# A change to a kernel

A Trainium2 kernel in raw Bass. Each change is traced through the code before it is run; then its result is given, and at the end why.

## The inputs

From the reference program:

~~~python
kernel_name = 'mk_seq_postln_d1_jaxref_r8_d1e1ea'
~~~

The reference program's inputs, by name, type and shape:

~~~text
L0_attn_x: float32 [2, 1024, 256]
L0_attn_wq_w: float32 [256, 256]
L0_attn_wq_b: float32 [256]
L0_attn_wk_w: float32 [64, 256]
L0_attn_wk_b: float32 [64]
L0_attn_wv_w: float32 [64, 256]
L0_attn_wv_b: float32 [64]
L0_attn_cp_w: float32 [256, 256]
L0_attn_cp_b: float32 [256]
L0_ffn_gate_w: float32 [16, 256]
L0_ffn_gate_b: float32 [16]
L0_ffn_w1_shared: float32 [256, 176]
L0_ffn_w2_shared: float32 [176, 256]
L0_ffn_w3_shared: float32 [256, 176]
L0_ffn_w1_routed: float32 [16, 256, 176]
L0_ffn_w2_routed: float32 [16, 176, 256]
L0_ffn_w3_routed: float32 [16, 256, 176]
~~~

## The kernel

This version passes the check below. Parts that the changes do not touch are left out, as marked.

~~~python
from contextlib import ExitStack
import concourse.bass as bass
import numpy as np
from concourse import mybir
F32 = mybir.dt.float32
F32R = mybir.dt.float32r
BF16 = mybir.dt.bfloat16
U16 = mybir.dt.uint16
U32 = mybir.dt.uint32
ALU = mybir.AluOpType
ACT = mybir.ActivationFunctionType
AX_X = mybir.AxisListType.X
P = 128
B, T, C = 2, 1024, 256
NH, G = 16, 4
# ... lines 16 to 18 left out
KC = C // P
TT = T // P
HALF = 512
NHALF = T // HALF
TH = HALF // P
NE, HID, TOPK = 16, 176, 4
# ... lines 25 to 39 left out
assert NHALF * NKV == TT
# ... lines 41 to 43 left out
NT = B * TT
NX = NE + 1
KA, KB, KB2 = P, HID - P, 64
REG = B * T + P
META = 3 * TOPK
ROW = C + META
# ... lines 50 to 63 stand in the diff
    if q:
        return [(i, (h,), c, HALF, c0) for i in range(TH, TT) for h in range(G) for c0, c in ((0, HALF), (HALF, (i + 1) * P - HALF))]
    units = [(0, (0, 1, 2, 3), P, P, 0)] + [(1, (h, h + 1), 2 * P, 2 * P, 0) for h in (0, 2)]
    units += [(i, (h,), (i + 1) * P, HALF, 0) for i in (2, 3) for h in range(G)]
# ... lines 68 to 80 left out
        for lag, name in ((0, "yT"), (1, "cp"), (2, "ln"), (3, "x1T")):
# ... lines 82 to 85 left out
S_KINDS = ("proj", "v", "smax", "norm", "cp", "gate", "rank", "list")
T_KINDS = ("wT", "xT", "st", "mrow", "yT", "x1T")
# ... lines 88 to 106 left out
    if kind in ("st", "pv"):
# ... lines 108 to 117 left out
    after = {("wA", 0, 3): [("evac", 0)]}
# ... lines 119 to 135 left out
        kind = item[0]
# ... lines 137 to 208 left out
        if kind in S_KINDS and len(rings["S"]) >= 4:
            at_ = max(at_, rings["S"][-4])
        if kind in T_KINDS and len(rings["T"]) >= 3:
# ... lines 212 to 217 left out
        kind = item[0]
        if kind in ("split", "evac", "ln"):
# ... lines 220 to 222 left out
        if kind in ("kload", "qload"):
# ... lines 224 to 226 left out
        kind = item[0]
# ... lines 228 to 236 left out
        if kind in T_KINDS:
            rings["T"].append(end + HOP)
        if kind in S_KINDS:
            rings["S"].append(end + HOP)
        end += HOP
        if kind in ("split", "cp") or kind == "st" and item[3] == G - 1 and exp_steps(HEADGROUPS[item[1]][1])[item[2]][2]:
# ... lines 243 to 250 left out
        elif kind in ("kload", "qload"):
# ... lines 252 to 256 left out
        elif kind in ("ln", "gate"):
# ... lines 258 to 263 left out
        at_, item = scatters.pop(0)
# ... lines 265 to 334 left out
        item = streams[rank][at[rank]]
# ... lines 336 to 347 left out
        for item in seq[state[2]:]:
# ... lines 349 to 351 left out
        for to, v in zip((background, parts, lows, scatters), state[5]):
# ... lines 353 to 377 left out
LASTU = [("wU", s) for s in range(10, NX)]
def rows_steps():
# ... lines 380 to 386 stand in the diff
    return steps
# ... lines 388 to 394 stand in the diff
    return {item: n + 1 for n, item in enumerate(i for i in SEQ + LATE if i[0] in kinds)}
S_NO, T_NO = count(*S_KINDS), count(*T_KINDS)
LAST_NORM = [i for i in SEQ if i[0] == "norm"][-1]
BEFORE_LATE = {"S": sum(i[0] in S_KINDS for i in SEQ), "T": sum(i[0] in T_KINDS for i in SEQ)}
PV_NO, EVAC_NO = count("pv"), count("evac")
# ... lines 400 to 407 stand in the diff
QAT = (1, 2, 0)
BOUNDED = "counted on the chip from 16 experts and 80 tiles"
WORDER = [i[1:] for i in SEQ if i[0] == "wsplit"]
AORDER = [u for u in WORDER if u[0] != "wB"]
BORDER = [u for u in WORDER if u[0] == "wB"]
def attention_moe(nc, x, wq_w, wq_b, wk_w, wk_b, wv_w, wv_b, cp_w, cp_b, gate_w, gate_b,
# ... lines 414 to 418 left out
    with ctx:
        def sem(name):
            return ctx.enter_context(nc.semaphore(name))
        def pb(name, shape, dt=F32, stack=ctx):
            return stack.enter_context(nc.psum_tensor(name, shape, dt))
        place = [BASE]
        def sb(name, shape, dt=F32):
            width = 2 if dt is BF16 else 4
            size = -(-int(np.prod(shape[1:])) * width // 32) * 32
            t = nc.alloc_sbuf_tensor_at(name, shape, dt, offset=place[0])
            place[0] += size
            assert place[0] <= TOP, name
            return t
        ident = sb("ident", [P, P])
# ... lines 433 to 440 left out
        gwT = sb("gwT", [P, KC, NE])
# ... lines 442 to 449 left out
        lg = sb("lg", [P, TH, NE])
# ... lines 451 to 471 left out
        st1 = sb("st1", [P, 6])
        mv1 = sb("mv1", [P, 3, 2])
        ve1 = sb("ve1", [P, 3, 1])
        rs1 = sb("rs1", [P, 3, 1])
# ... lines 476 to 479 left out
        st2 = sb("st2", [P, 2, 6])
        mv2 = sb("mv2", [P, NSHP, 2, 2])
        ve2 = sb("ve2", [P, NSHP, 2])
        rs2 = sb("rs2", [P, NSHP, 2])
        sh2 = sb("sh2", [P, NSHP, 2])
        work = place[0]
        xh = sb("xh", [P, 2, 2, KC, P], F32R)
        xl = sb("xl", [P, 2, 2, KC, P], F32R)
        h1 = sb("h1", [P, 2, HID])
        z = sb("z", [P, 2, HID])
        t_ = sb("t", [P, 2, HID])
# ... lines 491 to 500 stand in the diff
        wB = sb("wB", [P, NX, C], F32R)
        wU = sb("wU", [P, NX, 2, KC, 2 * HID], F32R)
        place[0] = at_wA
        wA_raw = sb("wA_raw", [P, NX, 2, C])
        wB_raw = sb("wB_raw", [P, NX, C])
        wU_raw = sb("wU_raw", [P, NX, 2, KC, 2 * HID])
        weights_end = place[0]
        xs = sb("xs", [P, NXS, 2, ROW])
        ys = sb("ys", [P, NYS, 2, C])
        moe_end = place[0]
        place[0] = weights_end - NX * 2 * KC * 2 * HID * 4 + 2 * KC * 2 * HID * 4
        y4 = sb("y4", [P, NT, TOPK, C])
        assert place[0] <= weights_end
        place[0] = weights
# ... lines 515 to 533 left out
        V = [sb("V0", [P, TT, NKV, 2 * HD])]
        wU_at = weights + NX * C * 4
        slot = 2 * KC * 2 * HID * 4
        place[0] = wU_at + 9 * slot - 2 * G * HALF * 2 - KC * 3 * T * 2
        qp = sb("qp", [P, KC, 3, T], BF16)
# ... lines 539 to 555 stand in the diff
        psH = pb("psH", [P, 2, HALF], F32, moe)
        psG = pb("psG", [P, 2, 2, P], F32, moe)
        psR2 = pb("psR2", [P, HALF], F32, moe)
        psY = pb("psY", [P, 2, HALF], F32, moe)
# ... lines 560 to 571 left out
        s_ones = [sem(f"s_ones{b}") for b in range(B)]
        s_x = [[sem(f"s_xload{b}_{h}") for h in range(NHALF)] for b in range(B)]
        s_S = sem("s_S")
        s_Sfree = sem("s_Sfree")
        s_T = sem("s_T")
        s_Tfree = sem("s_Tfree")
# ... lines 578 to 580 left out
        s_kload = [[sem(f"s_kload{b}_{h}") for h in range(NHALF)] for b in range(B)]
# ... lines 582 to 586 left out
        s_pv = sem("s_pv")
        s_evac = sem("s_evac")
        s_var = sem("s_var")
# ... lines 590 to 595 stand in the diff
        s_scat = [sem(f"s_scat{i}") for i in range(GROUPS)]
        s_dve = sem("s_dve")
        s_pool = sem("s_pool")
        s_w = {u: sem("s_wld_" + "_".join(map(str, u))) for u in WORDER + LASTU}
        s_whi = sem("s_whi")
        s_wlo = sem("s_wlo")
        s_whi2 = sem("s_whi2")
        s_wlo2 = sem("s_wlo2")
        s_wlob = sem("s_wlob")
# ... lines 605 to 609 left out
        s_xs = [sem(f"s_xs{i}") for i in range(NXS)]
# ... lines 611 to 617 left out
        s_g = sem("s_g")
# ... lines 619 to 622 left out
        s_y0 = sem("s_y0")
        s_y1 = sem("s_y1")
        s_sel = sem("s_sel")
        s_ysc = [sem(f"s_ysc{i}") for i in range(NYS)]
# ... lines 627 to 632 stand in the diff
        s_rstd2 = sem("s_rstd2")
        s_norm2 = sem("s_norm2")
        s_out = sem("s_out")
        block = ctx.enter_context(nc.Block())
        x1 = x1row[:, :, 0:C]
        ID, WT, DT = slice(C, C + TOPK), slice(C + TOPK, C + 2 * TOPK), slice(C + 2 * TOPK, ROW)
        def tile_of(b, i):
            return b * TT + i
        def shared(m):
            return m < EARLY or m >= EARLY + NRP
        def shared_pair(m):
# ... lines 644 to 651 stand in the diff
                return [a[:, u[1]:u[2], n, :] for a, n in ((wA, 0), (wA, 1), (wA_raw, 1))]
            return [a[:, u[1], n, :, :] for a, n in ((wU, 0), (wU, 1), (wU_raw, 1))]
        def loads_of(u):
            return {"wA": 2 if u[1] == 0 else 1, "wB": 4 if u[1] == 0 else 2, "wU": 2}[u[0]]
        @block.sync
        def _(sp):
            def xload(b, half):
                t0 = b * T + half * HALF
                i0 = b * TT + half * TH
# ... lines 661 to 684 left out
            def load_weights(u):
                s = s_w[u]
                if u[0] == "wU":
                    e = u[1]
                    for n, (rt, shd) in enumerate(((w1_routed, w1_shared), (w3_routed, w3_shared))):
                        src = rt[e - 1] if e else shd
                        sp.dma_start(wU_raw[:, e, 1, :, n * HID:(n + 1) * HID],
                                     src.rearrange("(k p) h -> p k h", p=P)).then_inc(s, 16)
                    return
                lo, hi = u[1:]
                if u[0] == "wA":
                    parts = [(wA_raw[:, :, 1, :], slice(0, KA))]
                else:
                    parts = [(wB_raw[0:KB, :, :], slice(KA, HID)), (wB_raw[KB2:KB2 + KB, :, :], slice(KA, HID))]
                for to, rows in parts:
                    if lo == 0:
                        sp.dma_start(to[:, 0, :], w2_shared[rows, :]).then_inc(s, 16)
                    e0 = max(lo, 1)
                    sp.dma_start(to[:, e0:hi, :],
                                 w2_routed[e0 - 1:hi - 1, rows, :].rearrange("e h d -> h e d")).then_inc(s, 16)
# ... lines 705 to 721 left out
            def run(item):
                kind = item[0]
                if kind == "kload":
                    _, b, half = item
                    for part in range(3):
                        keys_part(b, half, part)
                        if (b, half) == (0, 0):
                            queries_part(0, part)
                elif kind == "qload":
                    s = item[1]
                    if s >= NSLOT:
                        last = 2 * (s - NSLOT) + 1
                        sp.wait_ge(s_T, T_NO[("st", last, len(exp_steps(HEADGROUPS[last][1])) - 1, G - 1)])
                    if s:
                        for part in range(3):
                            queries_part(s, part)
                    if s == 0:
                        xload(1, 0)
                        xload(1, 1)
                    if s == 3:
                        sp.wait_ge(s_const, CONSTS)
                        sp.dma_start(xs_dram[NE * REG:NE * REG + NE * P, :].rearrange("(m p) c -> p m c", p=P),
                                     padrow[:, :].unsqueeze(1).to_broadcast([P, NE, ROW])).then_inc(s_pad, 16)
                elif kind == "mrow":
                    k = item[1]
                    sp.wait_ge(s_Tfree, T_NO[item])
                    g = HEADGROUPS[k][2]
                    sp.dma_start(QS[ROWS:QROWS, QAT[(k // 2) % NSLOT], g % 2 * G:(g % 2 + 1) * G, :]
                                 .rearrange("s h (i t) -> s (h i) t", t=P), MT[:, :]).then_inc(s_mrow, 16)
                elif kind == "wload":
                    freed(item[1:])
                    load_weights(item[1:])
# ... lines 754 to 763 stand in the diff
                    sp.wait_ge(s_bi, 1)
                _, rows = nc.values_load_multi_w_load_instructions(
                    BI[0:1, e0:e0 + 2], engines=(mybir.EngineType.SP,), min_val=0, max_val=NX * REG - P,
# ... lines 767 to 778 stand in the diff
                    sp.wait_ge(s_pad, 16 * NX)
                if n % 2 == 0:
# ... lines 781 to 783 left out
                if n >= NXS:
                    sp.wait_ge(s_xT, EARLY + n - NXS + 1)
# ... lines 786 to 793 stand in the diff
            y4_rows = y4_dram.rearrange("(i p k) c -> p i (k c)", p=P, k=TOPK)
            for n in range(NSHP):
                for i, s in ((2 * n, s_y4a[n]), (2 * n + 1, s_y4b[n])):
                    sp.dma_start(y4[:, i, :, :].rearrange("p k c -> p (k c)"), y4_rows[:, i, :]).then_inc(s, 16)
            for n in range(NSHP):
                sp.wait_ge(s_norm2, 2 * (n + 1))
                sp.dma_start(out[2 * n * P:2 * (n + 1) * P, :].rearrange("(i p) c -> p i c", p=P),
                             x1[:, 2 * n:2 * n + 2, :]).then_inc(s_out, 16)
            sp.wait_ge(s_out, 16 * NSHP)
        @block.gpsimd
        def _(pool):
            chain = [0]
            def link(ins):
                chain[0] += 1
                ins.then_inc(s_pool, 1)
                pool.wait_ge(s_pool, chain[0])
# ... lines 810 to 845 left out
            def run(item):
                kind = item[0]
                if kind == "split":
                    _, b, m, half = item
                    n = PROJ_NO[("proj", b, m, half)] - 1
                    rows = KVW if m == 0 else P
                    part = (kp if m == 0 else qp[:, m - 1, :, :])[:, :, half * HALF:(half + 1) * HALF]
                    pool.wait_ge(s_part2, n + 1)
                    nc.gpsimd.tensor_tensor(part[:, 2, :], rest[0:rows, n % NREST, :], part[:, 1, :], ALU.subtract).then_inc(s_part3, 1)
                elif kind == "norm":
                    b, i = divmod(item[1], NHALF * NKV)
                    if item[1] == 0:
                        pool.wait_ge(s_wload2, 16 * WLOADS2)
                    if i == 0:
                        pool.wait_ge(s_T, T_NO[("xT", b, KC - 1, NHALF - 1)])
                    row = x1[:, tile_of(b, i), :]
                    nc.gpsimd.tensor_tensor(row, row, cpb_b[:, :], ALU.add).then_inc(s_res, 1)
                elif item in SEL_NO:
                    _, k, n, _ = item
                    pool.wait_ge(s_Tfree, T_NO[item])
                    blk = prob[:, (PV_NO[("pv", k, n)] - 1) % NPROB, :, 0:P]
                    nc.gpsimd.affine_select(out=blk, in_=blk, compare_op=ALU.is_ge, fill=0.0, base=0,
                                            pattern=[[0, G], [1, P]], channel_multiplier=-1).then_inc(s_diag, 1)
                elif kind == "cp":
                    n = CP_NO[item] - 1
                    pool.wait_ge(s_var, n + 1)
                    nc.gpsimd.tensor_tensor(rs1[:, n % 3, :], ve1[:, n % 3, :], eps_pow[:, 0:1], ALU.pow).then_inc(s_rs1, 1)
                    pool.wait_ge(s_rs1, n + 1)
                    nc.gpsimd.tensor_scalar(sh1[:, n % 3, :], mv1[:, n % 3, 0:1], rs1[:, n % 3, 0:1], -1.0,
                                            ALU.mult, ALU.mult).then_inc(s_rstd, 1)
                elif kind == "wzero":
                    pool.wait_ge(s_part3, len(PROJ_NO))
                    pool.wait_ge(s_Sfree, max(S_NO[("v", B - 1)], S_NO[("proj", B - 1, KC, 1)]))
                    nc.gpsimd.memset(wB_raw[:, :, :], 0.0).then_inc(s_wzero, 1)
                elif kind == "wsplit":
                    u = item[1:]
                    if u[0] == "wB":
                        return
                    pool.wait_ge(s_whi, WORDER.index(u) + 1)
                    hi, lo, raw = weight_part(u)
                    nc.gpsimd.tensor_tensor(lo, raw, hi.bitcast(F32), ALU.subtract).then_inc(s_wlo, 1)
                elif kind == "scat":
                    scatter_rows(*item[1:])
            for item in SEQ:
# ... lines 890 to 897 stand in the diff
                    pool.wait_ge(s, EARLY + n + 1)
                    nc.gpsimd.indirect_dma_start(
                        y4_dram, bass.IndirectOffsetOnAxis(ap=dst[:, n % NSEL, t:t + 1], axis=0),
                        ys[:, n % NYS, t, :], None, bounds_check=FAR - 1, oob_is_err=False).then_inc(s_ysc[n % NYS], 16)
            for n in range(NSCAT):
                scatter_rows(B - 1, NHALF - 1, n)
            for n in range(NRP):
# ... lines 905 to 913 stand in the diff
                act.dma_start(bq_n[:, m:m + 1], wq_b[m * P:(m + 1) * P].rearrange("(p a) -> p a", a=1)).then_inc(s_wk, 16)
            act.dma_start(wk_n[:, :], wk_w).then_inc(s_wk, 16)
# ... lines 916 to 918 left out
            def run(item):
                kind = item[0]
                if kind in T_KINDS:
                    ps = psR2 if item in LATE else psT[:, (T_NO[item] - 1) % 3, :]
                if kind == "st":
# ... lines 924 to 928 left out
                    act.wait_ge(s_T, T_NO[item])
                    nc.scalar.activation(prob[:, step % NPROB, h, 0:HALF - c0], ps[:, 0:HALF - c0], ACT.Exp).then_inc(s_Tfree, 1)
                elif kind == "evac":
                    k = item[1]
                    if k >= 2:
                        act.wait_ge(s_S, S_NO[("norm", k - 2)])
                    act.wait_ge(s_pv, PV_NO[("pv", k, len(exp_steps(HEADGROUPS[k][1])) - 1)])
                    nc.scalar.copy(O[:, k % 2, :], psO[:, :]).then_inc(s_evac, 1)
                elif kind == "wT":
                    act.wait_ge(s_T, T_NO[item])
                    if item[1] == 0:
                        nc.scalar.copy(wqT[:, :, :], ps.rearrange("p (k o) -> p k o", k=KC)).then_inc(s_Tfree, 1)
                    elif item[1] == 1:
                        o = KC * KVW
                        nc.scalar.copy(wkT[:, :, :], ps[:, 0:o].rearrange("p (k o) -> p k o", k=KC)).then_inc(s_bias, 1)
                        nc.scalar.copy(bq[:, :], ps[:, o:o + KC]).then_inc(s_bias, 1)
# ... lines 945 to 952 left out
                elif kind == "xT":
                    _, b, k, half = item
                    if b and (k, half) == (0, 0):
                        act.wait_ge(s_S, max(S_NO[("v", b - 1)], S_NO[("proj", b - 1, KC, 1)]))
                    act.wait_ge(s_T, T_NO[item])
                    nc.scalar.copy(xT[:, k, half * HALF:(half + 1) * HALF], ps).then_inc(s_Tfree, 1)
                elif kind == "proj":
# ... lines 960 to 969 left out
                    act.wait_ge(s_S, S_NO[item])
                    nc.scalar.activation(part[:, 0, :], psS[0:rows, (S_NO[item] - 1) % 4, 0:HALF], ACT.Identity,
                                         bias=bias).then_inc(s_part1, 1)
                elif kind == "split":
# ... lines 974 to 977 left out
                    act.wait_ge(s_Sfree, S_NO[("proj", b, m, half)])
                    nc.scalar.copy(part[:, 1, :], rest[0:rows, n % NREST, :]).then_inc(s_part2, 1)
                elif kind == "yT":
                    act.wait_ge(s_T, T_NO[item])
                    nc.scalar.copy(yT[:, item[2] % 2, :, :], ps[:, 0:C].rearrange("p (k t) -> p k t", k=KC)).then_inc(s_Tfree, 1)
                elif kind == "ln":
# ... lines 984 to 990 stand in the diff
                    if k:
                        act.wait_ge(s_mrow, 16 * k)
                    act.wait_ge(s_T, T_NO[item])
                    nc.scalar.copy(MT[:, :], ps[0:MROWS * G * TH, :].bitcast(BF16)[:, 0:P]).then_inc(s_Tfree, 1)
# ... lines 995 to 1005 stand in the diff
                    nc.scalar.activation(lg[:, :, :], lg[:, :, :], ACT.Tanh, scale=0.5).then_inc(s_th, 1)
                elif kind == "wsplit":
                    u = item[1:]
                    act.wait_ge(s_w[u], 16 * loads_of(u))
                    if u[0] == "wB":
                        if u[1]:
                            act.wait_ge(s_wlob, BORDER.index(u))
                        nc.scalar.copy(wBt[KB2:P, 0:u[2] - u[1], :], wB_raw[KB2:P, u[1]:u[2], :])
                        nc.scalar.copy(wB[0:KB2, u[1]:u[2], :], wB_raw[0:KB2, u[1]:u[2], :]).then_inc(s_whi, 1)
                    else:
                        hi, lo, raw = weight_part(u)
                        nc.scalar.copy(hi, raw).then_inc(s_whi, 1)
            for item in SEQ:
                run(item)
            def split_rows(m):
# ... lines 1021 to 1023 left out
                nc.scalar.copy(xh[:, m % 2, :, :, :], psX[:, :, :, :]).then_inc(s_xh, 1)
            def first_hidden(m):
# ... lines 1026 to 1029 left out
                nc.scalar.copy(h1[:, :, :], psH[:, :, 0:HID]).then_inc(s_h1, 1)
            def tanh(m):
                if m:
                    act.wait_ge(s_g, m)
                if shared(m):
                    act.wait_ge(s_h1, m + 1)
                    src = h1
                else:
                    act.wait_ge(s_z, m + 1)
                    src = z
# ... lines 1040 to 1045 left out
            def scaled(m):
# ... lines 1047 to 1053 left out
                for t, done in enumerate((s_y0, s_y1)):
                    nc.scalar.activation(ys[:, n % NYS, t, :], psY[:, t, 0:C], ACT.Identity,
                                         scale=sel[:, n % NSEL, t, 0:1]).then_inc(done, 1)
            act.wait_ge(s_pv, len(PV_NO))
            for i in range(-2, NPAIR + 2):
# ... lines 1059 to 1074 left out
                for u in LAST_AT.get(i, ()):
                    act.wait_ge(s_w[u], 32)
                    hi, lo, raw = weight_part(u)
                    nc.scalar.copy(hi, raw).then_inc(s_whi2, 1)
            for n in range(NSHP):
                act.wait_ge(s_shift, n + 1)
                for t in range(2):
                    row = x1[:, 2 * n + t, :]
# ... lines 1083 to 1085 left out
        def _(dve):
            chain = [0]
            def link(ins):
                chain[0] += 1
                ins.then_inc(s_dve, 1)
                dve.wait_ge(s_dve, chain[0])
# ... lines 1092 to 1108 left out
            def run(item):
# ... lines 1110 to 1134 left out
                elif kind == "v":
                    b = item[1]
                    nc.vector.tensor_tensor(V[b][:, :, :, 0:HD], ps[:, 0:HALF].rearrange("p (i v d) -> p i v d", i=TT, v=NKV),
                                            bv_b[:, :].rearrange("p (v d) -> p v d", v=NKV).unsqueeze(1)
                                            .to_broadcast([P, TT, NKV, HD]), ALU.add).then_inc(s_Sfree, 1)
                elif kind == "smax":
# ... lines 1141 to 1145 left out
                    src = ps[:, 0:len(heads) * dist].rearrange("p (h n) -> p h n", h=len(heads))[:, :, 0:cols]
                    nc.vector.tensor_reduce(out=MX[:, c0 // HALF, heads[0]:heads[-1] + 1, i - TH * q], in_=src, op=ALU.max,
                                            axis=AX_X).then_inc(s_Sfree, 1)
                    if n == len(max_units(q)) - 1:
                        dve.wait_ge(s_Sfree, S_NO[item])
# ... lines 1151 to 1154 left out
                        nc.vector.scalar_tensor_tensor(out=M2[:, 1, :], in0=mx, scalar=-1.0, in1=M2[:, 0, :],
                                                       op0=ALU.mult, op1=ALU.subtract).then_inc(s_m2, 1)
                elif kind == "norm":
                    k = item[1]
                    b, q, g = HEADGROUPS[k]
                    if g == 0 and k >= 2 * NKV:
                        dve.wait_ge(s_T, T_NO[("yT", b - 1, q * TH + TH - 1)])
                    if k:
                        dve.wait_ge(s_Sfree, S_NO[("norm", k - 1)])
                    ps = ps[:, 0:HALF].rearrange("p (i h w) -> p i h w", i=TH, h=G)
                    rc4 = rc[:, :].rearrange("p (i h a) -> p i h a", i=TH, a=1)
                    link(nc.vector.reciprocal(rc4, ps[:, :, :, HD:HD + 1]))
                    nc.vector.tensor_tensor(y[q][:, :, g * KVW:(g + 1) * KVW].rearrange("p i (h d) -> p i h d", h=G),
                                            ps[:, :, :, 0:HD], rc4.to_broadcast([P, TH, G, HD]), ALU.mult).then_inc(s_Sfree, 1)
# ... lines 1169 to 1184 stand in the diff
                    t0 = tile_of(b, q * TH)
                    tiles = slice(t0, t0 + TH)
                    dve.wait_ge(s_th, h + 1)
                    link(nc.vector.scalar_tensor_tensor(
                        out=lg[:, :, :], in0=lg[:, :, :], scalar=0.5,
                        in1=gb_b[:, :].unsqueeze(1).to_broadcast([P, TH, NE]), op0=ALU.mult, op1=ALU.add))
                    for i in range(TH):
                        last = nc.vector.max(out=top[:, i, :], in_=lg[:, i, :])
# ... lines 1193 to 1208 left out
                elif kind == "rank":
# ... lines 1210 to 1213 left out
                    nc.vector.tensor_tensor(base[:, :], ps[:, TH * NE:TH * NE + NE], base[:, :], ALU.add).then_inc(s_Sfree, 1)
# ... lines 1215 to 1270 left out
            def low_rows(m):
                dve.wait_ge(s_xh, m + 1)
                nc.vector.tensor_tensor(xl[:, m % 2, :, :, :], psX[:, :, :, :], xh[:, m % 2, :, :, :].bitcast(F32),
                                        ALU.subtract).then_inc(s_xl, 1)
            def product(m):
                dve.wait_ge(s_h1, m + 1)
                if m:
                    dve.wait_ge(s_g, m)
                nc.vector.tensor_tensor(z[:, :, :], h1[:, :, :], psH[:, :, HID:2 * HID], ALU.mult).then_inc(s_z, 1)
            def gated(m):
                dve.wait_ge(s_tanh, m + 1)
                dve.wait_ge(s_z, m + 1)
                if m:
# ... lines 1284 to 1295 stand in the diff
                                        ALU.subtract).then_inc(s_gl, 1)
            def match(n):
                j = n % NSEL
                dve.wait_ge(s_xs[n % NXS], 32 * (n // NXS + 1))
                if n >= NSEL:
                    dve.wait_ge(s_y0, EARLY + n - NSEL + 1)
                    dve.wait_ge(s_y1, EARLY + n - NSEL + 1)
                    dve.wait_ge(s_ysc[n % NYS], 32 * ((n - NSEL) // NYS + 1))
                for t in range(2):
                    row = xs[:, n % NXS, t, :]
# ... lines 1306 to 1311 left out
                nc.vector.tensor_scalar(dst[:, j, :], sel[:, j, :, 1], float(FAR), None, ALU.add).then_inc(s_sel, 1)
            def scaled(m):
# ... lines 1314 to 1320 left out
                for t, s in enumerate((s_y0, s_y1)):
                    row = x1[:, 2 * n + t, :]
                    nc.vector.scalar_tensor_tensor(out=row, in0=psY[:, t, 0:C], scalar=0.5, in1=row,
                                                   op0=ALU.mult, op1=ALU.add).then_inc(s, 1)
            for i in range(-2, NPAIR + 2):
# ... lines 1326 to 1329 left out
                if i + 2 < NPAIR:
                    low_rows(i + 2)
                    if not shared(i + 2):
                        if 2 * (i + 2 - EARLY) in (0, NFULL):
                            dve.wait_ge(s_Sfree, S_NO[("list", int(i + 2 > EARLY))])
                        match(i + 2 - EARLY)
                if 0 <= i + 1 < NPAIR:
                    product(i + 1)
                for item in late(i, 0):
                    run(item)
                if 0 <= i < NPAIR:
                    low_gated(i)
                for item in late(i, 1):
# ... lines 1343 to 1365 stand in the diff
                link(last)
                nc.vector.tensor_scalar(ve2[:, n, :], mv2[:, n, :, 1], EPS, None, ALU.add).then_inc(s_var2, 1)
            def shifts(n):
                dve.wait_ge(s_rstd2, n + 1)
                nc.vector.scalar_tensor_tensor(out=sh2[:, n, :], in0=mv2[:, n, :, 0], scalar=-1.0, in1=rs2[:, n, :],
                                               op0=ALU.mult, op1=ALU.mult).then_inc(s_shift, 1)
            dve.wait_ge(s_y0, NPAIR)
            dve.wait_ge(s_y1, NPAIR)
            for n in range(NSHP):
# ... lines 1375 to 1377 left out
            shifts(NSHP - 1)
        @block.tensor
        def _(pe):
            mm = nc.tensor.matmul
            pe.wait_ge(s_const, 6)
# ... lines 1383 to 1388 stand in the diff
                    ps = psR if kind in S_KINDS else psR2
                    if kind in S_KINDS:
                        pe.wait_ge(s_Sfree, S_NO[item] - 1)
                    else:
                        pe.wait_ge(s_Tfree, T_NO[item] - 1)
                elif kind in S_KINDS:
                    if S_NO[item] > 4:
                        pe.wait_ge(s_Sfree, S_NO[item] - 4)
                    ps = psS[:, (S_NO[item] - 1) % 4, :]
                elif kind in T_KINDS:
                    if T_NO[item] > 3:
                        pe.wait_ge(s_Tfree, T_NO[item] - 3)
                    ps = psT[:, (T_NO[item] - 1) % 3, :]
                if kind == "st":
# ... lines 1403 to 1407 left out
                    mm(ps[:, 0:HALF - c0], KS[b][:, g, j * P:(j + 1) * P],
                       QS[:, QAT[(k // 2) % NSLOT], g % 2 * G + h, c0:HALF], start=True, stop=True).then_inc(s_T, 1)
# ... lines 1410 to 1487 left out
                elif kind == "proj":
# ... lines 1489 to 1495 left out
                    last.then_inc(s_S, 1)
                elif kind == "v":
                    pe.wait_ge(s_Tfree, T_NO[("xT", item[1], KC - 1, NHALF - 1)])
                    if item[1] == 0:
                        pe.wait_ge(s_Tfree, T_NO[("wT", 2)])
# ... lines 1501 to 1504 left out
                    last.then_inc(s_S, 1)
                elif kind == "yT":
                    _, b, i = item
                    k = (b * NHALF + i // TH) * NKV + NKV - 1
                    pe.wait_ge(s_Sfree, S_NO[("norm", k)])
# ... lines 1510 to 1512 left out
                elif kind == "cp":
                    _, b, i = item
                    pe.wait_ge(s_Tfree, max(T_NO[("yT", b, i)], T_NO[("wT", 3)]))
                    for k in range(KC):
                        last = mm(ps[:, 0:C], yT[:, i % 2, k, :], cpT[:, k, :], start=(k == 0), stop=(k == KC - 1))
                    last.then_inc(s_S, 1)
                elif kind == "x1T":
                    _, b, i = item
                    n = LN_NO[("ln", b, i)] - 1
                    pe.wait_ge(s_x1, n + 1)
                    for k in range(KC):
                        last = nc.tensor.transpose(ps[:, k * P:(k + 1) * P], x1[:, tile_of(b, i), k * P:(k + 1) * P], ident[:, :])
                    last.then_inc(s_T, 1)
# ... lines 1526 to 1536 stand in the diff
                    flat = pick[:, :, :].rearrange("p i e -> p (i e)")
                    w = TH * NE
                    mm(ps[:, 0:w], tri_b[:, :], flat, start=True, stop=False)
                    for i in range(1, TH):
                        mm(ps[:, i * NE:w], ones_b[:, :], flat[:, 0:w - i * NE], start=False, stop=(i == TH - 1))
                    for i in range(TH):
                        last = mm(ps[:, w:w + NE], ones_b[:, :], pick[:, i, :], start=(i == 0), stop=(i == TH - 1))
                    last.then_inc(s_S, 1)
                elif kind == "list":
# ... lines 1546 to 1548 left out
                    last.then_inc(s_S, 1)
# ... lines 1550 to 1553 left out
            for item in SEQ:
                if item == LAST_NORM:
                    pe.wait_ge(s_Tfree, BEFORE_LATE["T"])
# ... lines 1557 to 1559 left out
            pe.wait_ge(s_Sfree, BEFORE_LATE["S"])
            pe.wait_ge(s_evac, NK)
            experts = {}
            def rows_back(m):
                if m:
                    pe.wait_ge(s_xl, m)
                if shared(m):
                    pe.wait_ge(s_x1, NT if m >= EARLY else 2 * EARLY)
                    n = shared_pair(m)
                    src = x1row[:, 2 * n:2 * n + 2, :]
                else:
                    n = m - EARLY
                    pe.wait_ge(s_xs[n % NXS], 32 * (n // NXS + 1))
                    src = xs[:, n % NXS, :, :]
# ... lines 1574 to 1614 left out
            def down(m):
                pe.wait_ge(s_gl, m + 1)
                if m:
                    pe.wait_ge(s_y0, m)
                    pe.wait_ge(s_y1, m)
# ... lines 1620 to 1628 left out
            for i in range(-2, NPAIR + 1):
                if i + 2 < NPAIR:
                    rows_back(i + 2)
                if 0 <= i + 1 < NPAIR:
                    up(i + 1)
                for item in late(i, 0):
                    run(item)
                if i in (-2, -1):
                    keep_warm(2)
                if 0 <= i < NPAIR:
                    gated_back(i)
                if i - 1 >= 0:
# ... lines 1641 to 1654 stand in the diff
_INS = ['L0_attn_x', 'L0_attn_wq_w', 'L0_attn_wq_b', 'L0_attn_wk_w', 'L0_attn_wk_b', 'L0_attn_wv_w', 'L0_attn_wv_b',
        'L0_attn_cp_w', 'L0_attn_cp_b', 'L0_ffn_gate_w', 'L0_ffn_gate_b', 'L0_ffn_w1_shared', 'L0_ffn_w2_shared',
        'L0_ffn_w3_shared', 'L0_ffn_w1_routed', 'L0_ffn_w2_routed', 'L0_ffn_w3_routed']
def shape_constants():
    half = HD // 2
    theta = 1.0 / 10000.0 ** (np.arange(half, dtype=np.float32) * 2.0 / HD)
    def rotation(heads, per, scale):
# ... lines 1662 to 1674 left out
def kernel(**inputs):
# ... lines 1676 to 1681 left out
    for name, a in [(n, _np.ascontiguousarray(inputs[n])) for n in _INS] + shape_constants():
# ... lines 1683 to 1685 left out
        args.append(nc.dram_tensor(f"in_{name}_dram", a.shape, _mybir.dt.from_np(a.dtype), kind="ExternalInput").ap())
    args.append(nc.dram_tensor("out_0_dram", (B * T, C), _mybir.dt.float32, kind="ExternalOutput").ap())
# ... lines 1688 to 1690 left out
~~~

## The check

Each version is built for the chip and then run in the instruction-level simulator with its race detector on. The run must end, and the outputs must be finite and agree with the reference within bounds. A version can fail by a data race, a semaphore race, a deadlock, NaN or inf, wrong values, a read of memory that it has not written, or a refusal by the build. The simulator fills memory that was never written with NaN and refuses most reads of bytes that still belong to an earlier tile.

## Change 1, to the kernel above

~~~diff
--- before.py
+++ after.py
@@ -50,14 +50,19 @@
 NTILE = 2 * -(-(B * T * TOPK // P + NE) // 2)
 NRP = NTILE // 2
 NSHP = NT // 2
-EARLY = NSHP - TH // 2
+EARLY = 4
 NFULL = ((GROUPS - 1) * HALF * TOPK - NE * (P - 1)) // P // 4 * 4
 NPAIR = NRP + NSHP
 LASTR = EARLY + NRP - 1
-SUMS = [(n, t) for n in range(NSHP) for t in ((1, 0) if n in (3, 6) else (1,))]
+ADDER = (("pool", "pool"), ("pe", "pe"), ("pool", "dve"), ("pe", "pool"), ("dve", "pe"), ("pool", "pe"), ("dve", "pe"), ("dve", "pe"))
+SUMS = [(n, t) for n in range(NSHP) for t in range(2) if ADDER[n][t] == "pe"]
+FIRST_LATE = [s for s in SUMS if s[0] >= 2][0]
+POOLED = [(n, t) for n in range(NSHP) for t in range(2) if ADDER[n][t] == "pool"]
+POWS_AFTER = {(2, 0): (0,), (3, 1): (1,), (5, 0): (2, 3, 4)}
 FAR = B * T * TOPK
 NXS, NYS, NSEL = 3, 2, 6
 NSCAT = 8
+PAD0 = 5
 HEADGROUPS = [(b, q, g) for b in range(B) for q in range(NHALF) for g in range(NKV)]
 NK = len(HEADGROUPS)
 def max_units(q):
@@ -380,7 +385,7 @@
     b, q = B - 1, NHALF - 1
     steps = []
     for s in range(TH + 3):
-        steps.append([(name, b, q * TH + s - lag) for lag, name in ((0, "yT"), (1, "cp"), (2, "ln"), (3, "x1T"))
+        steps.append([(name, b, q * TH + s - lag) for lag, name in ((0, "yT"), (4, "logits"), (1, "cp"), (2, "ln"), (3, "x1T"))
                       if 0 <= s - lag < TH])
     steps += [[("gate", b, q)], [("route", b, q)], [("hits", b, q)], [("shares", b, q), ("rank", b, q)],
               [("counts", 1)], [("tiles", 1)], [("list", 1)]]
@@ -388,7 +393,8 @@
 SEQ = plan()
 STEPS_LATE = rows_steps()
 LATE = [item for step in STEPS_LATE for item in step]
-SLOTS = dict(zip([(i, second) for i in range(-2, 2) for second in range(2)] + [(i, 0) for i in range(2, 8)], STEPS_LATE))
+SLOTS = dict(zip([(i, second) for i in range(-2, 2) for second in range(2)] + [(2, 0), (3, 0), (3, 1), (4, 0), (5, 0), (6, 0)],
+                 STEPS_LATE))
 def late(i, second):
     return SLOTS.get((i, second), [])
 def count(*kinds):
@@ -400,8 +406,10 @@
 PROJ_NO, CP_NO, LN_NO = count("proj"), count("cp"), count("ln")
 SEL_NO = {item: n + 1 for n, item in enumerate(
     i for i in SEQ if i[0] == "st" and i[3] == G - 1 and exp_steps(HEADGROUPS[i[1]][1])[i[2]][2])}
-LASTCP, LASTGATE = ("cp", B - 1, TT - 1), ("gate", B - 1, NHALF - 1)
-LAST_AT = {-1: LASTU[0:2], 0: LASTU[2:4], 1: LASTU[4:6], 2: LASTU[6:]}
+LASTCP = ("cp", B - 1, TT - 1)
+UNDER = 5
+LAST_AT = {-2: LASTU[0:1], -1: LASTU[1:3], 0: LASTU[3:UNDER], 1: LASTU[UNDER:]}
+LOWS_AFTER = {1: LASTU[0:1], 2: LASTU[1:2], 3: LASTU[2:]}
 BASE, TOP = 16512, 229344
 CONSTS, MASKS = 15, 10
 ONES_PAIR = 1.0019378662109375
@@ -491,10 +499,11 @@
         w_ = sb("w", [P, 2, 2 * P])
         gh = sb("gh", [P, 2, 2, 2, P], F32R)
         gl = sb("gl", [P, 2, 2, 2, P], F32R)
+        x1L = sb("x1L", [P, 2, KC, P])
         work_end = place[0]
         place[0] = work
         prob = sb("prob", [P, NPROB, G, HALF])
-        assert work_end <= place[0]
+        place[0] = max(place[0], work_end)
         at_wA = place[0]
         wA = sb("wA", [P, NX, 2, C], F32R)
         weights = place[0]
@@ -539,17 +548,19 @@
         QS = sb("QS", [QROWS, NSLOT, 2 * G, HALF], BF16)
         KS.append(sb("KS1", [QROWS, NKV, T], BF16))
         V.append(sb("V1", [P, TT, NKV, 2 * HD]))
-        y = [sb(f"y{i}", [P, TH, C]) for i in range(2)]
+        y = [sb("y0", [P, TH, C])]
         O = sb("O", [P, 2, HALF])
+        y.append(sb("y1", [P, TH, C]))
         yT = sb("yT", [P, 2, KC, P])
         cpT = sb("cpT", [P, KC, C])
         assert place[0] <= weights_end, (place[0], weights_end)
         place[0] = weights_end
-        r = sb("r", [P, 3, C])
         x1T = sb("x1T", [P, KC, HALF])
-        rc = sb("rc", [P, G * TH])
         wBt = sb("wBt", [P, 3, C], F32R)
         assert place[0] <= moe_end
+        place[0] = moe_end
+        r = sb("r", [P, 2, C])
+        rc = sb("rc", [P, G * TH])
         moe = ExitStack()
         psR = pb("psR", [P, HALF], F32, moe)
         psX = pb("psX", [P, 2, KC, P], F32, moe)
@@ -590,6 +601,7 @@
         s_rstd = sem("s_rstd")
         s_rs1 = sem("s_rs1")
         s_x1 = sem("s_x1")
+        s_logits = sem("s_logits")
         s_th = sem("s_th")
         s_pick = sem("s_pick")
         s_slot = sem("s_slot")
@@ -627,6 +639,7 @@
         s_y4a = [sem(f"s_y4a_{i}") for i in range(NSHP)]
         s_y4b = [sem(f"s_y4b_{i}") for i in range(NSHP)]
         s_sum = sem("s_sum")
+        s_added = sem("s_added")
         s_shift = sem("s_shift")
         s_st2 = sem("s_st2")
         s_var2 = sem("s_var2")
@@ -644,8 +657,8 @@
             return m if m < EARLY else m - NRP
         def sum_bank(n, t):
             c = slice(0, C) if t else slice(C, 2 * C)
-            return (psX[:, 1 - t, :, :].rearrange("p k t -> p (k t)"), psG[:, 1 - t, :, :].rearrange("p k t -> p (k t)"),
-                    psR[:, c], psR2[:, c], psH[:, 0, c], psH[:, 1, c], psY[:, 0, c], psY[:, 1, c])[n]
+            return (psR[:, c], psR2[:, c], psX[:, 1 - t, :, :].rearrange("p k t -> p (k t)"),
+                    psG[:, 1 - t, :, :].rearrange("p k t -> p (k t)"), psH[:, 0, c], psH[:, 1, c], psY[:, 0, c], psY[:, 1, c])[n]
         def weight_part(u):
             kind = u[0]
             if kind == "wA":
@@ -754,10 +767,8 @@
             for item in SEQ:
                 run(item)
             sp.wait_ge(s_pv, len(PV_NO))
-            for u in LASTU[0:4]:
-                load_weights(u)
-            sp.wait_ge(s_S, S_NO[LASTCP])
-            for u in LASTU[4:]:
+            sp.wait_ge(s_S, S_NO[("norm", NK - 2)])
+            for u in LASTU[:UNDER]:
                 load_weights(u)
             def pads(e0):
                 if e0 == 0:
@@ -767,12 +778,16 @@
                     skip_runtime_bounds_check_because=BOUNDED)
                 for row in rows:
                     sp.dma_start(xs_dram[bass.ds(row, P), :], padrow[:, :]).then_inc(s_pad, 16)
-            sp.wait_ge(s_S, S_NO[LASTGATE])
+            sp.wait_ge(s_S, S_NO[("gate", B - 1, NHALF - 2)])
+            sp.wait_ge(s_wlob, len(BORDER))
             sp.wait_ge(s_Sfree, S_NO[("list", 0)])
             for h in range(GROUPS - 1):
                 sp.wait_ge(s_scat[h], 16 * TH * TOPK)
-            sp.wait_ge(s_wlob, len(BORDER))
             for n in range(NRP):
+                if n == 2:
+                    sp.wait_ge(s_S, S_NO[LASTCP])
+                    for u in LASTU[UNDER:]:
+                        load_weights(u)
                 if 2 * n == NFULL:
                     sp.wait_ge(s_Sfree, S_NO[("list", 1)])
                     sp.wait_ge(s_scat[GROUPS - 1], 16 * TH * TOPK)
@@ -786,8 +801,8 @@
                     sp.wait_ge(s_sel, n - NXS + 1)
                 for t in range(2):
                     sp.dma_start(xs[:, n % NXS, t, :], xs_dram[bass.ds(rows[2 * (n % 2) + t], P), :]).then_inc(s_xs[n % NXS], 16)
-                if 0 <= n - NXS + 1 < NE // 2:
-                    pads(2 * (n - NXS + 1))
+                if 0 <= n - PAD0 < NE // 2:
+                    pads(2 * (n - PAD0))
             sp.wait_ge(s_up, EARLY + NRP)
             for i in range(NYS):
                 sp.wait_ge(s_ysc[i], 32 * ((NRP - i + NYS - 1) // NYS))
@@ -890,8 +905,12 @@
                 run(item)
             pool.wait_ge(s_pv, len(PV_NO))
             nc.gpsimd.memset(w_[:, :, :], 0.0).then_inc(s_gzero, 1)
-            for item in LATE:
-                run(item)
+            for n in range(TH):
+                run(("cp", B - 1, TT - TH + n))
+                for u in LOWS_AFTER.get(n, ()):
+                    pool.wait_ge(s_whi2, LASTU.index(u) + 1)
+                    hi, lo, raw = weight_part(u)
+                    nc.gpsimd.tensor_tensor(lo, raw, hi.bitcast(F32), ALU.subtract).then_inc(s_wlo2, 1)
             def send(n):
                 pool.wait_ge(s_sel, n + 1)
                 for t, s in enumerate((s_y0, s_y1)):
@@ -905,9 +924,23 @@
                 send(n)
                 if NSCAT + n < TH * TOPK:
                     scatter_rows(B - 1, NHALF - 1, NSCAT + n)
-            for n in range(NSHP):
+            def token_rows(n, t):
+                i = 2 * n + t
+                pool.wait_ge((s_y4a, s_y4b)[t][n], 16)
+                link(nc.gpsimd.tensor_tensor(y4[:, i, 0:2, :], y4[:, i, 0:2, :], y4[:, i, 2:4, :], ALU.add))
+                link(nc.gpsimd.tensor_tensor(y4[:, i, 0, :], y4[:, i, 0, :], y4[:, i, 1, :], ALU.add))
+                if n >= EARLY:
+                    pool.wait_ge((s_y0, s_y1)[t], n + NRP + 1)
+                nc.gpsimd.tensor_tensor(x1[:, i, :], x1[:, i, :], y4[:, i, 0, :], ALU.add).then_inc(s_added, 1)
+            def rstd(n):
                 pool.wait_ge(s_var2, n + 1)
                 nc.gpsimd.tensor_tensor(rs2[:, n, :], ve2[:, n, :], eps_pow[:, 0:2], ALU.pow).then_inc(s_rstd2, 1)
+            for n, t in POOLED:
+                token_rows(n, t)
+                for before in POWS_AFTER.get((n, t), ()):
+                    rstd(before)
+            for n in range(5, NSHP):
+                rstd(n)
         @block.scalar
         def _(act):
             for m in range(KC):
@@ -984,7 +1017,7 @@
                     _, b, i = item
                     n = LN_NO[item] - 1
                     act.wait_ge(s_rstd, n + 1)
-                    nc.scalar.activation(x1[:, tile_of(b, i), :], r[:, n % 3, :], ACT.Identity, scale=rs1[:, n % 3, 0:1],
+                    nc.scalar.activation(x1[:, tile_of(b, i), :], r[:, n % 2, :], ACT.Identity, scale=rs1[:, n % 3, 0:1],
                                          bias=sh1[:, n % 3, 0:1]).then_inc(s_x1, 1)
                 elif kind == "mrow":
                     k = item[1]
@@ -995,11 +1028,15 @@
                 elif kind == "x1T":
                     _, b, i = item
                     h = b * NHALF + i // TH
-                    if h and i % TH == 0:
+                    to = x1T[:, :, (i % TH) * P:(i % TH + 1) * P]
+                    if item in LATE:
+                        if i % TH >= 2:
+                            act.wait_ge(s_logits, i % TH - 1)
+                        to = x1L[:, i % 2, :, :]
+                    elif h and i % TH == 0:
                         act.wait_ge(s_S, S_NO[("gate",) + divmod(h - 1, NHALF)])
                     act.wait_ge(s_T, T_NO[item])
-                    nc.scalar.copy(x1T[:, :, (i % TH) * P:(i % TH + 1) * P],
-                                   ps[:, 0:C].rearrange("p (k t) -> p k t", k=KC)).then_inc(s_Tfree, 1)
+                    nc.scalar.copy(to, ps[:, 0:C].rearrange("p (k t) -> p k t", k=KC)).then_inc(s_Tfree, 1)
                 elif kind == "route":
                     _, b, q = item
                     act.wait_ge(s_Sfree, S_NO[("gate", b, q)])
@@ -1169,16 +1206,17 @@
                 elif kind == "cp":
                     _, b, i = item
                     n = CP_NO[item] - 1
-                    if n >= 3:
-                        dve.wait_ge(s_x1, n - 2)
+                    if n >= 2:
+                        dve.wait_ge(s_x1, n - 1)
                     dve.wait_ge(s_res, b * TT + i + 1)
-                    nc.vector.tensor_tensor(r[:, n % 3, :], ps[:, 0:C], x1[:, tile_of(b, i), :], ALU.add).then_inc(s_Sfree, 1)
+                    nc.vector.tensor_tensor(r[:, n % 2, :], ps[:, 0:C], x1[:, tile_of(b, i), :], ALU.add).then_inc(s_Sfree, 1)
                     dve.wait_ge(s_Sfree, S_NO[item])
-                    link(nc.vector.bn_stats(st1[:, :], r[:, n % 3, :]))
+                    link(nc.vector.bn_stats(st1[:, :], r[:, n % 2, :]))
                     link(nc.vector.bn_aggr(mv1[:, n % 3, :], st1[:, :]))
                     nc.vector.tensor_scalar(ve1[:, n % 3, :], mv1[:, n % 3, 1:2], EPS, None, ALU.add).then_inc(s_var, 1)
                 elif kind == "gate":
-                    nc.vector.tensor_copy(lg[:, :, :], ps[:, 0:TH * NE].rearrange("p (i e) -> p i e", i=TH)).then_inc(s_Sfree, 1)
+                    src = ps[:, C:C + TH * NE] if item in LATE else ps[:, 0:TH * NE]
+                    nc.vector.tensor_copy(lg[:, :, :], src.rearrange("p (i e) -> p i e", i=TH)).then_inc(s_Sfree, 1)
                 elif kind == "route":
                     _, b, q = item
                     h = b * NHALF + q
@@ -1284,12 +1322,10 @@
                     dve.wait_ge(s_gT, m)
                 else:
                     dve.wait_ge(s_gzero, 1)
-                nc.vector.scalar_tensor_tensor(out=w_[:, :, 0:KA], in0=t_[:, :, 0:KA], scalar=1.0, in1=z[:, :, 0:KA],
+                nc.vector.scalar_tensor_tensor(out=w_[:, :, 0:HID], in0=t_[:, :, :], scalar=1.0, in1=z[:, :, :],
                                                op0=ALU.add, op1=ALU.mult)
-                for n in range(2):
-                    last = nc.vector.scalar_tensor_tensor(out=w_[:, :, KA + n * KB2:KA + n * KB2 + KB], in0=t_[:, :, KA:HID],
-                                                          scalar=1.0, in1=z[:, :, KA:HID], op0=ALU.add, op1=ALU.mult)
-                last.then_inc(s_g, 1)
+                nc.vector.scalar_tensor_tensor(out=w_[:, :, KA + KB2:KA + KB2 + KB], in0=t_[:, :, KA:HID], scalar=1.0,
+                                               in1=z[:, :, KA:HID], op0=ALU.add, op1=ALU.mult).then_inc(s_g, 1)
             def low_gated(m):
                 dve.wait_ge(s_gh, m + 1)
                 nc.vector.tensor_tensor(gl[:, m % 2, :, :, :], psG[:, :, :, :], gh[:, m % 2, :, :, :].bitcast(F32),
@@ -1343,23 +1379,21 @@
                     run(item)
                 if i - 1 == LASTR:
                     scaled(LASTR)
-                for u in LAST_AT.get(i - 1, ()):
-                    hi, lo, raw = weight_part(u)
-                    dve.wait_ge(s_whi2, LASTU.index(u) + 1)
-                    nc.vector.tensor_tensor(lo, raw, hi.bitcast(F32), ALU.subtract).then_inc(s_wlo2, 1)
             def token_sums(n):
-                i = 2 * n
-                if (n, 0) in SUMS:
-                    dve.wait_ge(s_sum, SUMS.index((n, 0)) + 1)
-                    nc.vector.bn_stats(st2[:, 0, :], sum_bank(n, 0))
-                else:
-                    dve.wait_ge(s_y4a[n], 16)
-                    link(nc.vector.tensor_tensor(y4[:, i, 0:2, :], y4[:, i, 0:2, :], y4[:, i, 2:4, :], ALU.add))
-                    link(nc.vector.tensor_tensor(y4[:, i, 0, :], y4[:, i, 0, :], y4[:, i, 1, :], ALU.add))
-                    link(nc.vector.tensor_tensor(x1[:, i, :], x1[:, i, :], y4[:, i, 0, :], ALU.add))
-                    nc.vector.bn_stats(st2[:, 0, :], x1[:, i, :])
-                dve.wait_ge(s_sum, SUMS.index((n, 1)) + 1)
-                last = nc.vector.bn_stats(st2[:, 1, :], sum_bank(n, 1))
+                for t in range(2):
+                    i = 2 * n + t
+                    row = x1[:, i, :]
+                    if ADDER[n][t] == "pe":
+                        dve.wait_ge(s_sum, max(SUMS.index(u) for u in SUMS if u[0] == n) + 1)
+                        row = sum_bank(n, t)
+                    elif ADDER[n][t] == "pool":
+                        dve.wait_ge(s_added, POOLED.index((n, t)) + 1)
+                    else:
+                        dve.wait_ge((s_y4a, s_y4b)[t][n], 16)
+                        link(nc.vector.tensor_tensor(y4[:, i, 0:2, :], y4[:, i, 0:2, :], y4[:, i, 2:4, :], ALU.add))
+                        link(nc.vector.tensor_tensor(y4[:, i, 0, :], y4[:, i, 0, :], y4[:, i, 1, :], ALU.add))
+                        link(nc.vector.tensor_tensor(row, row, y4[:, i, 0, :], ALU.add))
+                    last = nc.vector.bn_stats(st2[:, t, :], row)
                 link(last)
                 for t in range(2):
                     last = nc.vector.bn_aggr(mv2[:, n, t, :], st2[:, t, :])
@@ -1383,6 +1417,11 @@
             for n in range(WARM):
                 mm(psS[:, 0, :], ones_b[:, :], ones_b[:, :].unsqueeze(1).to_broadcast([P, HALF // P, P]), start=True, stop=True)
             pe.wait_ge(s_const, MASKS)
+            def late_logits(i):
+                for k in range(KC):
+                    last = mm(psR[:, C + i * NE:C + (i + 1) * NE], x1L[:, i % 2, k, :], gwT[:, k, :],
+                              start=(k == 0), stop=(k == KC - 1))
+                return last
             def run(item):
                 kind = item[0]
                 if item in LATE and kind in S_KINDS + T_KINDS:
@@ -1526,11 +1565,20 @@
                 elif kind == "gate":
                     _, b, q = item
                     pe.wait_ge(s_Tfree, T_NO[("x1T", b, q * TH + TH - 1)])
+                    if item in LATE:
+                        late_logits(TH - 1).then_inc(s_S, 1)
+                        return
                     for i in range(TH):
                         for k in range(KC):
                             last = mm(ps[:, i * NE:(i + 1) * NE], x1T[:, k, i * P:(i + 1) * P], gwT[:, k, :],
                                       start=(k == 0), stop=(k == KC - 1))
                     last.then_inc(s_S, 1)
+                elif kind == "logits":
+                    i = item[2] % TH
+                    if i < TH - 1:
+                        pe.wait_ge(s_Tfree, T_NO[("x1T",) + item[1:]])
+                        pe.wait_ge(s_Sfree, S_NO[LASTCP] - int(i == 0))
+                        late_logits(i).then_inc(s_logits, 1)
                 elif kind == "rank":
                     _, b, q = item
                     pe.wait_ge(s_pick, b * NHALF + q + 1)
@@ -1641,14 +1689,12 @@
                     down(i - 1)
                 for item in late(i, 1):
                     run(item)
-            pe.wait_ge(s_y0, NPAIR)
-            pe.wait_ge(s_y1, NPAIR)
-            for n in range(2):
-                mm(sum_bank(n, 1), ident[:, :], x1[:, 2 * n + 1, :], start=True, stop=False)
             for n, t in SUMS:
+                if (n, t) == FIRST_LATE:
+                    pe.wait_ge(s_y0, NPAIR)
+                    pe.wait_ge(s_y1, NPAIR)
                 pe.wait_ge((s_y4a, s_y4b)[t][n], 16)
-                if t == 0 or n > 1:
-                    mm(sum_bank(n, t), ident[:, :], x1[:, 2 * n + t, :], start=True, stop=False)
+                mm(sum_bank(n, t), ident[:, :], x1[:, 2 * n + t, :], start=True, stop=False)
                 for k in range(TOPK):
                     last = mm(sum_bank(n, t), ident[:, :], y4[:, 2 * n + t, k, :], start=False, stop=(k == TOPK - 1))
                 last.then_inc(s_sum, 1)
~~~

### Trace

1. Hunks in order.
- Constants: EARLY 6→4; SUMS is redefined from ADDER; ADDER, FIRST_LATE, POOLED, POWS_AFTER and PAD0=5 are new.
- LATE gains `logits`. SLOTS and LAST_AT are remapped, with UNDER=5, and LOWS_AFTER is new.
- SBUF: x1L joins the work area; y0, O, y1 are reordered; r (3→2 slots) and rc move past moe_end.
- New s_logits and s_added; sum_bank is permuted.
- SP: waits before the last wU loads and the xs loads; pads run later.
- Pool: only late `cp`, low weight halves, row additions, interleaved pow.
- ACT: r index, and x1L for late x1T.
- DVE: `cp` depth 2, late gate source, merged `w_` write, no low halves, token_sums by ADDER.
- PE: late_logits, gate, and the closing sums.

2. Slot map. TH=4 gives 7 row steps plus 7 more, so 14. SLOTS has 8+6=14 keys, and none is dropped. Logits has lag 4 with s≤6, so only tiles 0,1,2 are emitted; tile 3 is issued by the late gate through `late_logits(TH - 1)`.

3. psR sharing. `cp` uses columns 0..255, logits 256..319. Could PE write logits while DVE reads `cp` from the same bank? Logits 0 comes just before LASTCP and waits for `S_NO[LASTCP] - int(i == 0)`, so cp 2 has been read. Logits 1 and 2 wait for LASTCP itself. The late gate waits for s_Sfree at its number minus one, again LASTCP. No overlap remains. The start flag of LASTCP clears bits over the bank but keeps data, as the Trainium skill's PSUM page states; logits 0 has already finished both k steps, so its data stands. The gate's DVE copy from `ps[:, C:C + TH * NE]` finds all four tiles, because matmuls complete in program order.

4. x1L. Late x1T of tiles 0,1 writes slots 0,1. Tile 2 waits s_logits≥1, tile 3 waits ≥2: readers of slots 0 and 1. Tile 2 is step 5 and logits 0 is step 4; tile 3 is step 6 and logits 1 step 5, so no cycle. Its bytes overlap only prob, or lie past it; ACT waits `s_pv, len(PV_NO)` before late work. Closed.

5. r with two slots. cp n waits s_x1≥n-1, which means ln n-2 has read r[n%2]. In the rows, cp n is step n+1 and ln n-2 is step n, so the wait refers backwards. rs1, mv1 and sh1 stay three deep under a stricter wait. The plan order of earlier halves is left out.

6. Addresses in wU. One slot is 2·2·352·4=5632 bytes, 17 slots 95744. Counting back from weights_end with HD=16, NKV=4: cpT 93696..95744, yT 91648.., y1 87552..91648, O 83456..87552, y0 79360..83456. Slots 10..14 are 56320..84480: they hit y0 and the first 1024 bytes of O, in O[:,0]. Is O[:,0] still live? Its last reader is norm 14, and SP waits `S_NO[("norm", NK - 2)]`; norm 15 uses O[:,1]. y0 is last read by yT of (1, q=0), on PE; these are in SEQ, after norm 11. That they precede norm 14 rests on the left-out planner. Slots 15,16 at 84480..95744 hit O, y1, yT, cpT; they wait LASTCP, whose matmul reads yT and cpT last. Closed.

7. xs over x1T and wBt. Late x1T no longer writes x1T, so its last reader is gate (1,0), awaited by SP, as is `s_wlob, len(BORDER)`. r and rc, still live late, lie beyond moe_end. Space: x1L adds 2048 bytes to 22656, 24704 in all; the constants are partly unprinted, so the total cannot be formed, and `assert place[0] <= TOP` guards it.

8. Cycle through SP. ACT at i=1 waits for slots 15,16; SP issues them at n=2 after LASTCP, which PE runs at i=0. xs n=0,1 need only groups 0..2 and list 0, all in SEQ. Routed work starts at m=4, i=2. Pool: after cp index 1 it waits s_whi2≥1 (ACT i=-2), after index 2 ≥2 (i=-1), after index 3 up to 7 (i=1). ACT needs cp index 3's rstd at step 5, i=0, before the ≥3 wait. No loop.

9. Pads. n-5 in 0..7 gives n=5..12, before n=16 (NFULL=32). pads(0) follows load 5 and may wait s_bi. Load 6 is m=10, first used at i=8, while the last late step is i=6. Closed.

10. Pool low halves: raw minus hi, with s_whi2 waited per unit, incrementing s_wlo2 in LASTU order like the removed DVE code. PE's s_wlo2 waits are left out. Pool touches no PSUM here.

11. `w_`: 0:176 covers KA plus 48; the second write is 192..239. The same bytes as before; 176..191 and 240..255 keep the memset zeros.

12. Closing adds. POOLED is (0,0),(0,1),(2,0),(3,1),(5,0). y4 rows have their own semaphores. For n<4, x1 was updated at m<4, and send has already waited s_y0 and s_y1 up to 44. For n=5 it waits 5+40+1=46, exactly m=45. The two y4 additions are linked, and the third increments s_added, awaited by DVE with index+1.

13. Pow order: rstd 0, 1, 2..4, then 5..7, matching s_rstd2 counts. rstd 0 follows (2,0), rstd 1 follows (3,1), neither of which waits on DVE's closing work. rstd 2 follows (5,0), needing s_y4a and s_y0. If DVE shifts lag one behind, token_sums(3) needs (3,1), already before rstd 1. No cycle.

14. PE sums: (1,0),(1,1),(3,0),(4,1),(5,1),(6,1),(7,1). n=1 runs before NPAIR, in psR2; its last ACT read was awaited by the late gate via s_Tfree. x1 tiles 2,3 are final after m=1, and down(47) waited s_y0≥47. DVE waits the maximum count of its n, so both halves of psR2 are written before any read. (3,0) in psG follows s_gl at 48; psH and psY follow the s_y0 and s_y1 waits at NPAIR. The banks are distinct per n.

15. ACT's final source choice between sum_bank and row is left out; whether it tests SUMS membership cannot be seen. s_sum, through s_var2 and s_shift, orders its overwrite of x1.

16. Weighing: no printed line leaves a fault. The riskiest new access is the load of slot 14 over y0 and O[:,0]; the wait on norm NK-2 closes O, and PE order likely closes y0. Remaining risk lies in unseen planner order, space, and ACT's final read. The forecast is a pass.

Verdict before the run: it passes the check (chance of passing: 79 in 100).

### Result

The version passed the check.

## Why change 1 passed

A near version failed with a data race:

~~~text
PsumBankConflict: PSUM bank conflict (core 0): Activation READ(psR2) and the earlier PE WRITE(psR2) both use PSUM bank 5, partitions 0-31, and nothing orders them: the earlier instruction is PE instruction #1794 and engine Activation is only synchronized with PE instructions through #1792.
Prior Instruction I-9532 :  PE Matmult out=[dt.float32@psR2_set+256:[[512, 128], [1, 16]]] in=[dt.float32@gwT_58_set+16:[[32, 128], [1, 16]], dt.float32@x1L_110_set+128:[[512, 128], [1, 128]]] start_tensor_calc=False stop_tensor_calc=True tile_size=(128, 128) tile_position=(0, 0)  update:S[s_logits]++1
[cut]
~~~

From that version to this one:

~~~diff
--- before.py
+++ after.py
@@ -386,5 +386,5 @@
     steps = []
     for s in range(TH + 3):
-        steps.append([(name, b, q * TH + s - lag) for lag, name in ((0, "yT"), (1, "cp"), (2, "ln"), (3, "x1T"), (4, "logits"))
+        steps.append([(name, b, q * TH + s - lag) for lag, name in ((0, "yT"), (4, "logits"), (1, "cp"), (2, "ln"), (3, "x1T"))
                       if 0 <= s - lag < TH])
     steps += [[("gate", b, q)], [("route", b, q)], [("hits", b, q)], [("shares", b, q), ("rank", b, q)],
@@ -1216,5 +1216,5 @@
                     nc.vector.tensor_scalar(ve1[:, n % 3, :], mv1[:, n % 3, 1:2], EPS, None, ALU.add).then_inc(s_var, 1)
                 elif kind == "gate":
-                    src = psR2[:, C:C + TH * NE] if item in LATE else ps[:, 0:TH * NE]
+                    src = ps[:, C:C + TH * NE] if item in LATE else ps[:, 0:TH * NE]
                     nc.vector.tensor_copy(lg[:, :, :], src.rearrange("p (i e) -> p i e", i=TH)).then_inc(s_Sfree, 1)
                 elif kind == "route":
@@ -1385,5 +1385,5 @@
                     row = x1[:, i, :]
                     if ADDER[n][t] == "pe":
-                        dve.wait_ge(s_sum, SUMS.index((n, t)) + 1)
+                        dve.wait_ge(s_sum, max(SUMS.index(u) for u in SUMS if u[0] == n) + 1)
                         row = sum_bank(n, t)
                     elif ADDER[n][t] == "pool":
@@ -1420,5 +1420,5 @@
             def late_logits(i):
                 for k in range(KC):
-                    last = mm(psR2[:, C + i * NE:C + (i + 1) * NE], x1L[:, i % 2, k, :], gwT[:, k, :],
+                    last = mm(psR[:, C + i * NE:C + (i + 1) * NE], x1L[:, i % 2, k, :], gwT[:, k, :],
                               start=(k == 0), stop=(k == KC - 1))
                 return last
@@ -1578,4 +1578,5 @@
                     if i < TH - 1:
                         pe.wait_ge(s_Tfree, T_NO[("x1T",) + item[1:]])
+                        pe.wait_ge(s_Sfree, S_NO[LASTCP] - int(i == 0))
                         late_logits(i).then_inc(s_logits, 1)
                 elif kind == "rank":
~~~

The fragile place is where the late logits share a PSUM bank. The rule is the message's: accesses by two engines to one bank and the same partitions must be ordered. The Trainium skill's PSUM page says the same per bank × quadrant, disjoint columns included.

In the near version `late_logits` wrote `psR2[:, C + i * NE:C + (i + 1) * NE]`. Late T items also use psR2, and ACT copies them out. At step 4 PE issued x1T of tile 1 into psR2 and then logits 0. That logits item had waited only for the x1T copy of tile 0. The message shows PE #1794 writing psR2+256 from x1L+128 (tile 0, k=1), while ACT is synchronised only through #1792. The ACT read is likely the tile 1 x1T copy.

This version writes psR, whose late reader is DVE. `pe.wait_ge(s_Sfree, S_NO[LASTCP] - int(i == 0))` orders each write behind that reader. Logits 0 now sits before `cp` in its step, so the count minus one covers cp 2, the last issued. Logits 1 and 2 wait for LASTCP itself. The late gate's usual `S_NO[item] - 1` is LASTCP again. The gate copy reads `ps[:, C:C + TH * NE]`, the same bank.

The trace in hindsight. The forecast was right. Step 3 decided it: it put the logits in psR columns 256..319, placed logits 0 before LASTCP and quoted the wait that separates PE from DVE.

Step 6 names only y0 and O under slots 10 to 14. QS, KS1 and V1 lie there too, behind `sp.wait_ge(s_pv, len(PV_NO))`.

Steps 5 and 6 (planner order), 7 (space), 10 (PE's s_wlo2 waits) and 15 (ACT's final source) rested on left-out lines. The pass settles these for the simulator; nothing is settled for the chip (not run).

To carry over. When matmul output moves into spare columns of a PSUM bank that another engine reads, check that every such write is ordered against every read of any column of that bank in the same partitions: the write waits for the read, or the read for the write. Recheck the count whenever the issue order beside it changes.
